# Layer-normalised graph attention with top-16 edge softmax and residual output

A Trainium2 kernel in raw Bass, and a series of changes to it. Each change is traced through the code, then its result is given.

The kernel normalises the node features into `H_table`, then walks B = 100 blocks of 125 nodes with their edges, and adds a residual at the end of each block. For each block Pool gathers up to 18 tiles of 128 source rows into one of four `Et` buffers by indirect DMA; the first 16 are always gathered, except that from block 1 on ACT's `share` copies tile 0 out of the previous block's buffer. PE expands node queries through one-hot matrices, DVE forms the edge scores, selects the best 16 per node and computes edge weights, and PE aggregates and projects in PSUM. Engines are ordered by `Line` semaphores, which count named steps per block, while the gathers are counted by `s_gp` and `s_g`, and `s_er` rises once a block.

## The inputs

The reference program's inputs, by name, type and shape:

~~~text
x: float32 [12500, 128]
src: int32 [200000]
dst: int32 [200000]
edge_weight: float32 [200000]
L0_gnn_W_self: float32 [128, 128]
L0_gnn_W_msg: float32 [128, 128]
L0_gnn_W_Q: float32 [128, 128]
L0_gnn_W_K: float32 [128, 128]
~~~

## The kernel

This version passes the check below. Parts that the changes do not touch are left out, as marked.

~~~python
import concourse.bass as bass
from concourse import mybir
from contextlib import ExitStack
class Line:
    def __init__(self, sem, names):
        self.sem, self.names = sem, names
        self.done = 0
    def mark(self, ins, b, name):
        at = b * len(self.names) + self.names.index(name)
        assert at == self.done, (b, name, self.done)
        self.done += 1
        ins.then_inc(self.sem, 1)
    def at(self, b, name):
        return b * len(self.names) + self.names.index(name) + 1
    def wait(self, eng, b, name):
        if b >= 0:
            eng.wait_ge(self.sem, self.at(b, name))
def gnn_kernel(nc, x, src, dst, ew, w_self, w_msg, w_q, w_k, out):
    f32, i32, bf16, i16 = mybir.dt.float32, mybir.dt.int32, mybir.dt.bfloat16, mybir.dt.int16
    ALU, ACT, AX = mybir.AluOpType, mybir.ActivationFunctionType, mybir.AxisListType
    N, D, M = 12500, 128, 200000
    NB, B = 125, 100
    T, TP, SLOT = 18, 18, 48
    DW = 3 * SLOT + 2
    CAP = T * 128
    RUN = 1600
    NR = M // RUN
    MP = M + CAP
    ROWS = 98
    SCALE = 1.0 / D ** 0.5
    NEG = -3.0e38
    TAKEN = -3.4e38
    LEAST = -2.0e38
    TINY = 1.0e-30
    EPS = 1e-5
    GG = [4, 4, 4, 2, 4]
    GQ = [4, 4, 4, 4, 2]
    OC = [0, 6, 12, 18]
    RED = [8, 10]
    GP = [5, 5, 4, 4]
    SURE = 16
    AHEAD = 8
    CH = [16, 16, 16, 14, 14, 12, 10]
    NCH = len(CH)
    C0 = [sum(CH[:c]) for c in range(NCH + 1)]
    RBC = 3
    CP = [4, 4, 4, 4, 4, 4, 3]
    H = nc.dram_tensor("H_table", [N, D], f32, kind="Internal").ap()
    D16 = nc.dram_tensor("D16_table", [1, MP], i16, kind="Internal").ap()
    META = nc.dram_tensor("META_table", [4, MP], f32, kind="Internal").ap()
    ctx = ExitStack()
    with ctx:
        def sb(name, shape, dt=f32):
            return ctx.enter_context(nc.sbuf_tensor(name, shape, dt))
        def pb(name):
            return ctx.enter_context(nc.psum_tensor(name, [128, 512], f32))
        def sem(name):
            return ctx.enter_context(nc.semaphore(name))
# ... lines 59 to 67 left out
        A = sb("A", [128, 128])
# ... lines 69 to 72 left out
        X = sb("X", [128, ROWS, 128])
# ... lines 74 to 101 left out
        MR = [sb(f"MR{q}", [128, 128]) for q in range(2)]
        dec_ = [sb(f"dec{q}", [128, TP]) for q in range(3)]
        idx = [sb(f"idx{q}", [128, TP], i32) for q in range(3)]
        dB = [a[:, 0:T * 64].bitcast(i16) for a in (rawt, ewtt)]
        hb = [sb(f"hb{q}", [128, 128]) for q in range(2)]
        xb = [sb(f"xb{q}", [128, 128]) for q in range(2)]
        hT = [sb(f"hT{q}", [128, 128]) for q in range(5)]
        G3 = [sb(f"G3{q}", [128, 3, 128], bf16) for q in range(2)]
        Gr = sb("Gr", [128, 128])
        Et = [sb(f"E{q}", [128, T * 128]) for q in range(2)] + [
            X[:, a:a + T, :].rearrange("p t d -> p (t d)") for a in (26, 26 + T)]
        P = X[:, 26 + 2 * T:26 + 3 * T, :].rearrange("p t d -> p (t d)")
        junk = X[:, 26 + 3 * T:26 + 4 * T, :].rearrange("p t d -> p (t d)")
        OT = [sb(f"OT{q}", [128, T, 128], bf16) for q in range(3)]
        O = [sb(f"O{q}", [128, T * 128], bf16) for q in range(3)]
# ... lines 117 to 137 left out
        DEG = sb("DEG", [128, B])
        CNT = sb("CNT", [128, B])
# ... lines 140 to 149 left out
        V = sb("V", [128, 3])
# ... lines 151 to 155 left out
        def weighted(b):
            return P if b < B - 1 else junk
        hot = X[:, 16, 0:B]
        hrow = X[0:1, 17:21, :].rearrange("p a b -> p (a b)")
# ... lines 160 to 162 left out
        FM = sb("FM", [128, 4])
# ... lines 164 to 167 left out
        FE, FOT, FO, GF, DG, FW, FP, UA, EQ, KP, CU = (X[:, k, :] for k in range(11))
        C1, C2 = X[:, 12:14, :].rearrange("p a b -> p (a b)"), X[:, 14:16, :].rearrange("p a b -> p (a b)")
        FC = 16 + 128
        pAW = pb("pAW")
        pA, pW = pAW[:, 0:128], pAW[:, 128:128 + 9 * T].rearrange("p (t i v) -> p t i v", i=3, v=3)
        pBC = pb("pBC")
        pB, pC = pBC[:, 0:128], pBC[:, 128:256]
        pG = [pb(f"pG{g}") for g in range(3)]
        pS = pb("pS")
# ... lines 177 to 180 left out
        def gx(g):
            return pG[g][:, :] if g < 3 else pS[:, 256:512] if g == 3 else pT[:, :]
        s_x = [sem(f"s_x{c}") for c in range(NCH)]
        s_w = sem("s_w")
        s_dst = sem("s_dst")
        s_src = sem("s_src")
        s_ew = sem("s_ew")
        s_io = sem("s_io")
        s_v = sem("s_v")
        s_a = sem("s_a")
        s_p = sem("s_p")
        s_run = sem("s_run")
        s_ht = sem("s_ht")
        s_mt = sem("s_mt")
        s_mr = [sem(f"s_mr{q}") for q in range(2)]
        s_db = [sem(f"s_db{q}") for q in range(2)]
        s_hb = [sem(f"s_hb{q}") for q in range(2)]
        s_xb = [sem(f"s_xb{q}") for q in range(2)]
        s_st = [sem(f"s_st{q}") for q in range(2)]
        s_g = sem("s_g")
        s_er = sem("s_er")
        s_gp = [sem(f"s_gp{k}") for k in range(AHEAD)]
        s_relay = sem("s_relay")
        s_fl = sem("s_fl")
        s_fg = sem("s_fg")
        s_tick = sem("s_tick")
        SEL = ["deg", "pen", "Shm", "Sl", "Sm", "m8a", "top", "mr1", "m8b", "thr", "cnt", "rec", "Vh", "Vr", "Vm", "Vl"]
        VM = Line(sem("VM"), [f"s{g}" for g in range(5)] + ["r0", "r1", "sd", "sh", "sr", "sm", "sl", "sw", "D"])
        VW = Line(sem("VW"), SEL + ["we", "dx", "ge", "gr", "w"])
        VF = Line(sem("VF"), ["fin"])
        VA = Line(sem("VA"), ["idx", "dec", "D01"])
        VB = Line(sem("VB"), ["Gr", "Gl"])
        VO = Line(sem("VO"), ["O0", "O1", "O2"])
        PG = Line(sem("PG"), ["Gx0", "Gx1", "Gx2", "Gx3"])
        PX = Line(sem("PX"), ["Gx4"])
        PT = Line(sem("PT"), [f"T{g}" for g in range(5)])
        PM = Line(sem("PM"), ["agg0", "agg1", "agg2", "agg3", "out"])
        PS_ = Line(sem("PSc"), ["Sc"])
        PW = Line(sem("PW"), ["Wx"])
        PA = Line(sem("PA"), ["mT"])
        PB = Line(sem("PB"), ["hT", "G"])
        LP = Line(sem("LP"), ["P2", "P3"])
        AC = Line(sem("AC"), ["cp"])
        AX_ = Line(sem("AX"), ["den"])
        AE = Line(sem("AE"), ["ed"])
        AT = Line(sem("AT"), [f"T{g}" for g in range(5)])
        AU = Line(sem("AU"), ["U"])
        AM = Line(sem("AM"), ["P0", "P1", "P2", "P3"])
        AB = Line(sem("AB"), ["hT", "Gh", "Gm"])
        g0 = [sum(GG[:g]) for g in range(5)]
        q0 = [sum(GQ[:g]) for g in range(5)]
        p0 = [sum(GP[:g]) for g in range(4)]
        def landed(eng, b, t):
            if b >= 0:
                k = t % AHEAD
                eng.wait_ge(s_gp[k], 16 * ((1 if k < 2 else 2) * b + t // AHEAD + (0 if k == 1 else 1)))
        class Once:
            def __init__(self, sm, names):
                self.sem, self.names, self.done = sm, names, 0
            def mark(self, ins, name):
                assert self.names[self.done] == name, (name, self.names[self.done])
                self.done += 1
                ins.then_inc(self.sem, 1)
            def wait(self, eng, name):
                eng.wait_ge(self.sem, self.names.index(name) + 1)
        vn = ["zero", "ident", "identb", "mr0", "rawd", "neq", "val", "scan", "c1", "winr", "win", "wini",
              "ctmp", "carry", "stt"]
        for c in range(NCH + 1):
            if c < NCH:
                vn += [f"{k}{c}" for k in ("bn", "sum", "dif", "mean", "sq", "m2", "var")]
            if c > 0:
# ... lines 252 to 257 left out
        VS = Once(s_v, vn)
        AS = Once(s_a, ["dec", "d16", "srcf", "A", "WsT", "WmT"] + ["sq0"] + [f"{k}{c - 1 + (k == 'sq')}" for c in range(1, NCH) for k in ("sq", "h")] + [f"h{NCH - 1}"])
        PS = Once(s_p, ["smp", "A", "WsT", "WmT", "last", "rb"])
        IO = Once(s_io, ["iota", "pidx", "boff", "boffp", "thr", "eid", "cmask", "pad", "pad16", "slot"] +
# ... lines 262 to 265 left out
        first = 127 * ROWS - tail
        nht = sum(2 + (max(C0[c], first) < C0[c + 1]) for c in range(NCH))
        dst2 = dst.rearrange("(p r) -> p r", r=RUN)
        src2 = src.rearrange("(p r) -> p r", r=RUN)
        ew2 = ew.rearrange("(p r) -> p r", r=RUN)
        PARTS = [(0, 112), (112, 127)]
        R_ = slice(0, NB)
        def step(engine, fn, dmas=0):
            return ("step", engine, fn, dmas)
        def repeat(kind, steps):
            return (kind, None, steps, 0)
        def fetch(e, v):
            for k in (0, 1, 3):
                last = e.dma_start(FM[:, k:k + 1], META[k, bass.ds(v["e0"], 128)].rearrange("(p a) -> p a", a=1),
                                   allow_slow_non_contiguous=True).then_inc(s_fl, 16)
            return last
        SCORES = [
            step("SP", fetch, 3),
            step("DVE", lambda e, v: (e.tensor_copy(fidx[:, :], FM[:, 0:1]),
                                      e.tensor_tensor(fdl[:, :], FM[:, 1:2], bcol[:, :], ALU.subtract))[-1]),
            step("Pool", lambda e, v: e.indirect_dma_start(
                out=FE, out_offset=None, in_=H,
                in_offset=bass.IndirectOffsetOnAxis(ap=fidx[:, 0:1], axis=0)).then_inc(s_fg, 16), 1),
            step("DVE", lambda e, v: e.tensor_scalar(FOT, iota[:, :], fdl[:, 0:1], None, ALU.is_equal)),
            step("PE", lambda e, v: e.transpose(pA[R_, 0:128], FOT[:, R_], ident[:, :])),
            step("ACT", lambda e, v: e.activation(FO[R_, :], pA[R_, 0:128], ACT.Copy)),
            step("PE", lambda e, v: e.matmul(pB[:, 0:128], lhsT=FO[R_, :], rhs=GF[R_, :], start=True, stop=True)),
            step("DVE", lambda e, v: e.tensor_tensor_reduce(out=DG, in0=FE, in1=pB[:, 0:128], scale=1.0, scalar=0.0,
# ... lines 294 to 300 left out
        BEST = [
            step("DVE", lambda e, v: e.max(v8[R_, 0:8], C1[R_, 0:FC])),
            step("DVE", lambda e, v: e.match_replace(C2[R_, 0:FC], v8[R_, 0:8], C1[R_, 0:FC], TAKEN)),
            step("DVE", lambda e, v: e.max(v8[R_, 8:16], C2[R_, 0:FC])),
            step("DVE", lambda e, v: e.tensor_copy(C1[R_, 0:16], v8[R_, 0:16])),
        ]
        MIX = [
            step("DVE", lambda e, v: (e.scalar_tensor_tensor(EQ[R_, :], C1[R_, 16:FC], v8[R_, 15:16], FO[R_, :], ALU.is_equal, ALU.mult),
                                      e.tensor_scalar(KP[R_, :], C1[R_, 16:FC], v8[R_, 15:16], None, ALU.is_gt))[-1]),
            step("DVE", lambda e, v: e.tensor_tensor_scan(CU[R_, :], EQ[R_, :], EQ[R_, :], tie[R_, 0:1], ALU.add, ALU.max)),
            step("DVE", lambda e, v: e.tensor_copy(tie[R_, 0:1], CU[R_, 127:128])),
            step("DVE", lambda e, v: e.scalar_tensor_tensor(EQ[R_, :], CU[R_, :], tie[R_, 1:2], EQ[R_, :], ALU.is_le, ALU.mult)),
# ... lines 313 to 315 left out
            step("PE", lambda e, v: e.transpose(pB[:, R_], FW[R_, :], ident[R_, R_])),
            step("ACT", lambda e, v: e.activation(FP[:, R_], pB[:, R_], ACT.Copy)),
            step("PE", lambda e, v: e.matmul(pU[:, R_], lhsT=FE, rhs=FP[:, R_], start=True, stop=True)),
            step("DVE", lambda e, v: e.tensor_tensor(UA[:, R_], UA[:, R_], pU[:, R_], ALU.add)),
        ]
        HEAVY = [
            step("SP", lambda e, v: (e.dma_start(hb[0][R_, :], H[bass.ds(v["b"] * NB, NB), :]).then_inc(s_fl, 16),
                                     e.dma_start(xb[0][R_, :], x[bass.ds(v["b"] * NB, NB), :]).then_inc(s_fl, 16)), 2),
            step("DVE", lambda e, v: (e.memset(UA, 0.0), e.memset(C1[:, 0:16], NEG), e.memset(tie[:, 0:1], 0.0),
                                      e.tensor_copy(bcol[:, :], boff[:, bass.ds(v["b"], 1)]))[-1]),
            step("PE", lambda e, v: e.transpose(pB[:, R_], hb[0][R_, :], ident[R_, R_])),
            step("ACT", lambda e, v: e.activation(hT[0][:, R_], pB[:, R_], ACT.Copy)),
# ... lines 328 to 339 left out
            step("DVE", lambda e, v: e.scalar_tensor_tensor(ob[0][R_, :], pO[R_, :], 0.0, xb[0][R_, :], ALU.max, ALU.add)),
            step("SP", lambda e, v: e.dma_start(out[bass.ds(v["b"] * NB, NB), :], ob[0][R_, :]).then_inc(s_fl, 16), 1),
        ]
        FLAGS = [
# ... lines 344 to 360 left out
        CLOSE = [step("SP", None)]
        def relay(eng, me):
            place, mine = eng.alloc_register(f"place_{me}"), eng.alloc_register(f"mine_{me}")
            eng.reg_mov(place, 1)
            eng.reg_mov(mine, 0)
            v = {}
            def held(sm, value):
                eng.wait_ge(sm, value)
                eng.sem_inc(s_tick, 1)
            def walk(steps):
                behind = 0
                for kind, engine, what, dmas in steps:
                    if kind == "edges":
                        eng.reg_add(place, place, behind)
                        behind = 0
                        with eng.Fori(v["r0"], v["r1"], 128) as e0:
                            v["e0"] = e0
                            walk(what)
                        continue
                    if engine == me:
                        if behind:
                            eng.reg_add(place, place, behind)
                        behind = 0
                        held(s_relay, place)
                        if what is None:
                            eng.sem_inc(s_relay, 1)
                            behind += 1
                            continue
                        ins = what(eng, v)
                        if dmas > 0:
                            eng.reg_add(mine, mine, 16 * dmas)
                            held(s_fl if me == "SP" else s_fg, mine)
                            eng.sem_inc(s_relay, 1)
                        else:
                            ins.then_inc(s_relay, 1)
                    behind += 1
                if behind:
                    eng.reg_add(place, place, behind)
            def general():
                walk(CLOSE)
                held(s_relay, place)
                some = eng.value_load(hint[0:1, B:B + 1], min_val=0, max_val=B)
                with eng.If(some > 0):
                    with eng.Fori(0, B) as b:
                        v["b"] = b
                        this = eng.value_load(hint[0:1, bass.ds(b, 1)], min_val=0, max_val=1)
                        with eng.If(this > 0):
                            v["r0"] = eng.value_load(rbrow[0:1, bass.ds(b, 1)], min_val=0, max_val=M)
                            v["r1"] = eng.value_load(rbrow[0:1, bass.ds(b + 1, 1)], min_val=0, max_val=M)
                            walk(HEAVY)
            return walk, general
        block = ctx.enter_context(nc.Block())
        @block.sync
        def _(eng):
# ... lines 415 to 426 left out
            def put(row, tile):
                eng.dma_start(META[row, 0:M].rearrange("(p r) -> p r", r=RUN), tile).then_inc(s_mt, 16)
# ... lines 429 to 441 left out
            def meta(b):
                q = b % 2
                PA.wait(eng, b - 2, "mT")
                r = eng.value_load(alrow[0:1, b:b + 1], min_val=0, max_val=M)
                for k in range(4):
                    eng.dma_start(MR[q][32 * k:32 * k + T, :],
                                  META[k, bass.ds(r, CAP)].rearrange("(t e) -> t e", e=128)).then_inc(s_mr[q], 16)
            def spread(b):
                q = b % 2
                VO.wait(eng, b - 2, "O2")
                r = eng.value_load(alrow[0:1, b:b + 1], min_val=0, max_val=M)
                eng.dma_start(dB[q][:, :], D16[0:1, bass.ds(r, CAP)].to_broadcast([128, CAP])).then_inc(s_db[q], 16)
            def load_h(b):
                q = b % 2
                PB.wait(eng, b - 2, "hT")
                eng.dma_start(hb[q][0:NB, :], H[b * NB:(b + 1) * NB, :]).then_inc(s_hb[q], 16)
            def load_x(b):
                q = b % 2
                VF.wait(eng, b - 2, "fin")
                eng.dma_start(xb[q][0:NB, :], x[b * NB:(b + 1) * NB, :]).then_inc(s_xb[q], 16)
            def store(b):
                VF.wait(eng, b, "fin")
                eng.dma_start(out[b * NB:(b + 1) * NB, :], ob[b % 2][0:NB, :]).then_inc(s_st[b % 2], 16)
            for c in range(NCH):
                a, z = C0[c], C0[c + 1]
                AS.wait(eng, f"h{c}")
                IO.wait(eng, f"h{c}")
                for p, q in PARTS:
                    eng.dma_start(hr[p:q, a:z, :], X[p:q, a:z, :]).then_inc(s_ht, 16)
                lo = max(a, first)
                if lo < z:
                    eng.dma_start(H[tail + lo:tail + z, :].rearrange("(p r) d -> p r d", p=1), X[127:128, lo:z, :]).then_inc(s_ht, 16)
# ... lines 474 to 508 left out
        def _(eng):
            small = dict(allow_small_or_imprecise_dtypes=True)
            IO.mark(eng.iota(iota[:, :], pattern=[[1, 128]], base=0, channel_multiplier=0, **small), "iota")
            IO.mark(eng.iota(pidx[:, :], pattern=[[0, 1]], base=0, channel_multiplier=1, **small), "pidx")
            IO.mark(eng.iota(boff[:, :], pattern=[[NB, B]], base=0, channel_multiplier=0, **small), "boff")
            IO.mark(eng.iota(boffp[:, :], pattern=[[NB, B]], base=0, channel_multiplier=1, **small), "boffp")
            IO.mark(eng.iota(thr[:, :], pattern=[[0, 1]], base=0, channel_multiplier=NB, **small), "thr")
            IO.mark(eng.iota(eid, pattern=[[1, RUN]], base=0, channel_multiplier=RUN, **small), "eid")
            IO.mark(eng.iota(cmask[:, :], pattern=[[-1, NR]], base=0, channel_multiplier=1, **small), "cmask")
            VS.wait(eng, "wini")
            eng.indirect_dma_start(out=wrun, out_offset=None, in_=dst2,
                                   in_offset=bass.IndirectOffsetOnAxis(ap=wini[:, 0:1], axis=0)).then_inc(s_run, 16)
            IO.mark(eng.iota(pad[:, :], pattern=[[0, CAP]], base=0, channel_multiplier=-1, **small), "pad")
            IO.mark(eng.iota(pad16[:, :], pattern=[[0, CAP]], base=-1, channel_multiplier=0, **small), "pad16")
            VS.wait(eng, "stt")
            IO.mark(eng.tensor_tensor(stt[:, :], eid, stt[:, :], ALU.subtract), "slot")
            for c in range(NCH):
                VS.wait(eng, f"nmr{c}")
                for r in range(C0[c], C0[c] + CP[c]):
                    last = eng.tensor_scalar(X[:, r, :], X[:, r, :], rstd[:, r:r + 1], nmr[:, r:r + 1], ALU.mult, ALU.add)
                IO.mark(last, f"n{c}")
                IO.wait(eng, f"n{c}")
                rows = X[:, C0[c]:C0[c] + CP[c], :]
                IO.mark(eng.tensor_scalar(rows, rows, 0.0, None, ALU.max), f"h{c}")
            VS.wait(eng, "cp")
            VS.wait(eng, "zero")
            eng.wait_ge(s_ht, 16 * nht)
            def gather(b, t, signal):
                q = b % 4
                return eng.indirect_dma_start(
                    out=Et[q][:, t * 128:(t + 1) * 128], out_offset=None, in_=H,
                    in_offset=bass.IndirectOffsetOnAxis(ap=idx[b % 3][:, t:t + 1], axis=0)).then_inc(signal, 16)
            total = eng.alloc_register("total")
            eng.reg_mov(total, 0)
            def edges_of(b):
                r0 = eng.value_load(alrow[0:1, b:b + 1], min_val=0, max_val=M)
                r1 = eng.value_load(alrow[0:1, b + 1:b + 2], min_val=0, max_val=M)
                return eng.snap(r1 - r0, min_val=0, max_val=M)
            n = edges_of(0)
            for b in range(B):
                VA.wait(eng, b, "idx")
                PM.wait(eng, b - 4, "agg3")
                if b == 2:
                    VS.wait(eng, "zero2")
                AC.wait(eng, b - 4, "cp")
                for t in range(SURE, T):
                    with eng.If(n > (t - 1) * 128):
                        gather(b, t, s_g)
                        eng.reg_add(total, total, 16)
                eng.reg_add(total, total, 16)
                for t in range(1 if b else 0, SURE):
                    if t in (AHEAD, AHEAD + 1) and b > 0:
                        landed(eng, b - 1, t)
                    elif t >= AHEAD and t != AHEAD + 1:
                        landed(eng, b, t - AHEAD)
                    elif t < AHEAD and t != 1:
                        landed(eng, b - 1, t + AHEAD)
                    if t == 5:
                        eng.wait_ge(s_g, total)
                        eng.sem_inc(s_er, 1)
                    gather(b, t, s_g if t == 1 else s_gp[t % AHEAD])
                if b + 1 < B:
                    n = edges_of(b + 1)
            walk, general = relay(eng, "Pool")
            walk(FLAGS)
            general()
        @block.vector
        def _(eng):
            for q in range(2):
                eng.memset(Et[q][:, 16 * 128:], 0.0)
            eng.memset(zc[:, :], 0.0)
            eng.memset(epsc[:, :], EPS)
            eng.memset(ones[:, :], 1.0)
            eng.memset(s[:, :], 0.0)
            eng.memset(Dm[:, :, 3 * SLOT:], 1.0)
            VS.mark(eng.memset(rawi[0:1, 0:1], -1), "zero")
            IO.wait(eng, "pidx")
            VS.mark(eng.tensor_scalar(ident[:, :], iota[:, :], pidx[:, 0:1], None, ALU.is_equal), "ident")
            VS.mark(eng.tensor_scalar(identb[:, :], iota[:, :], pidx[:, 0:1], None, ALU.is_equal), "identb")
# ... lines 588 to 597 left out
            VS.wait(eng, "val")
            VS.mark(eng.tensor_tensor_scan(stt[:, :], neq, neq, 0.0, ALU.max, ALU.max), "scan")
            PS.wait(eng, "smp")
            VS.mark(eng.tensor_scalar(wjunk[:, 0:NR], pG[0][:, 0:NR], thr[:, 0:1], 0.0, ALU.is_lt, ALU.add,
                                      accum_out=cnt1[:, :]), "c1")
            VS.wait(eng, "c1")
            VS.mark(eng.tensor_scalar(win[:, :], cnt1[:, :], -1.0, 0.0, ALU.add, ALU.max), "winr")
            VS.wait(eng, "winr")
            VS.mark(eng.tensor_scalar(rb[:, :], win[:, :], float(RUN), None, ALU.mult), "win")
# ... lines 607 to 609 left out
            VS.wait(eng, "ctmp")
            VS.mark(eng.tensor_reduce(carry[:, :], ctmp[:, :], AX.X, ALU.max), "carry")
            VS.wait(eng, "carry")
            VS.mark(eng.tensor_scalar(stt[:, :], stt[:, :], carry[:, 0:1], None, ALU.max), "stt")
            def stats(c):
                a, z = C0[c], C0[c + 1]
# ... lines 616 to 629 left out
            def norms(c):
                a, z = C0[c], C0[c + 1]
                AS.wait(eng, f"sq{c}")
                VS.mark(eng.reciprocal(rstd[:, a:z], rstd[:, a:z]), f"rstd{c}")
                VS.wait(eng, f"rstd{c}")
                VS.mark(eng.scalar_tensor_tensor(nmr[:, a:z], mean[:, a:z], -1.0, rstd[:, a:z], ALU.mult, ALU.mult), f"nmr{c}")
            for c in range(NCH + 1):
# ... lines 637 to 647 left out
                if c == RBC + 1:
# ... lines 649 to 656 left out
                    VS.wait(eng, "step")
                    VS.mark(eng.tensor_scalar(cprow[:, 1:B + 1], cprow[:, 1:B + 1], (T - 1) * 128, None, ALU.min), "cp")
            R = slice(0, NB)
            def own(line, b, name, ins):
                line.mark(ins, b, name)
                line.wait(eng, b, name)
            def prep_meta(b):
                q = b % 3
                PA.wait(eng, b, "mT")
                yield VA.mark(eng.tensor_copy(idx[q][:, :], pA[:, 0:TP]), b, "idx")
                yield VA.mark(eng.tensor_copy(dec_[q][:, :], pA[:, 96:96 + TP]), b, "dec")
                yield VA.mark(eng.tensor_tensor(D01[q][:, :, :], iota[:, 0:SLOT].unsqueeze(1).to_broadcast([128, T, SLOT]),
                                                pA[:, 64:64 + TP].unsqueeze(2).to_broadcast([128, T, SLOT]),
                                                ALU.is_equal), b, "D01")
            def rest_of_g(b):
                AB.wait(eng, b, "Gh")
                VB.wait(eng, b - 1, "Gl")
                yield VB.mark(eng.tensor_tensor(Gr[R, :], pB[R, :], G3[b % 2][R, 0, :], ALU.subtract), b, "Gr")
                AB.wait(eng, b, "Gm")
                yield VB.mark(eng.tensor_tensor(G3[b % 2][R, 2, :], Gr[R, :], G3[b % 2][R, 1, :], ALU.subtract), b, "Gl")
            def nodes_of(b):
                q = b % 2
                eng.wait_ge(s_db[q], 16 * (b // 2 + 1))
                PW.wait(eng, b - 3, "Wx")
                for k in range(3):
                    yield VO.mark(eng.tensor_scalar(O[b % 3][:, OC[k] * 128:OC[k + 1] * 128], dB[q][:, OC[k] * 128:OC[k + 1] * 128],
                                                    boffp[:, b:b + 1], None, ALU.is_equal), b, f"O{k}")
            def finish(b):
                q = b % 2
                PM.wait(eng, b, "out")
                eng.wait_ge(s_xb[q], 16 * (b // 2 + 1))
                if b >= 2:
                    eng.wait_ge(s_st[q], 16 * (b // 2))
                yield VF.mark(eng.scalar_tensor_tensor(ob[q][R, :], pO[R, :], 0.0, xb[q][R, :], ALU.max, ALU.add), b, "fin")
            def scores(b):
                for g in range(5):
                    if g == 0:
                        eng.wait_ge(s_er, b + 1)
                    for t in range(max(g0[g], 0 if b == 0 else 2), min(g0[g] + GG[g], SURE)):
                        if t != 1:
                            landed(eng, b, t)
                    if g < 4:
                        PG.wait(eng, b, f"Gx{g}")
                    else:
                        PX.wait(eng, b, "Gx4")
                    c0, n = g0[g] * 128, GG[g] * 128
                    if g == 3:
                        PS_.wait(eng, b - 1, "Sc")
                    yield VM.mark(eng.tensor_tensor(junk[:, c0:c0 + n], Et[b % 4][:, c0:c0 + n], gx(g)[:, 0:n], ALU.mult), b, f"s{g}")
                t = 0
                for k in range(2):
                    n = RED[k]
                    VM.wait(eng, b, "s1" if k == 0 else "s4")
                    yield VM.mark(eng.tensor_reduce(s[:, t:t + n], junk[:, t * 128:(t + n) * 128].rearrange("p (t d) -> p t d", d=128),
                                                    AX.X, ALU.add), b, f"r{k}")
                    t += n
# ... lines 713 to 725 left out
            def spread_scores(b):
                PS_.wait(eng, b - 1, "Sc")
                VM.wait(eng, b, "sw")
                eng.tensor_tensor(DmW[:, :, 0:SLOT], D01[b % 3][:, :, :],
                                  pHM.unsqueeze(2).to_broadcast([128, T, SLOT]), ALU.mult)
                yield
                yield VM.mark(eng.tensor_tensor(Dm[:, :, 2 * SLOT:3 * SLOT], D01[b % 3][:, :, :],
                                                pL.unsqueeze(2).to_broadcast([128, T, SLOT]), ALU.mult), b, "D")
            def choose(b):
                def sel(name, ins):
                    VW.mark(ins, b, name)
                def after(name):
                    VW.wait(eng, b, name)
# ... lines 739 to 748 left out
                after("Sm")
                yield sel("m8a", eng.max(v8[R, 0:8], Sm[R, :]))
                after("m8a")
                yield sel("top", eng.tensor_scalar(V[R, 0:1], v8[R, 0:1], -1.0, None, ALU.mult))
                yield sel("mr1", eng.match_replace(S2[R, :], v8[R, 0:8], Sm[R, :], TAKEN))
                after("mr1")
                yield sel("m8b", eng.max(v8[R, 8:16], S2[R, :]))
                after("m8b")
                yield sel("thr", eng.tensor_scalar(V[R, 1:2], v8[R, 15:16], LEAST, TINY, ALU.max, ALU.subtract))
                after("thr")
                yield sel("cnt", eng.tensor_scalar(over[R, :], Sm[R, :], V[R, 1:2], 0.0, ALU.is_ge, ALU.add,
# ... lines 760 to 770 left out
            def weights(b):
                eng.wait_ge(PW.sem, PW.at(b, "Wx"))
                yield VW.mark(eng.tensor_reduce(we[:, :, :], pW.rearrange("p t i v -> p t v i"), AX.X, ALU.add), b, "we")
                VW.wait(eng, b, "we")
                yield VW.mark(eng.tensor_tensor(dx[:, :], sd[b % 2][:, :], we[:, :, 0], ALU.add), b, "dx")
                yield VW.mark(eng.tensor_tensor(ge[:, :], sd[b % 2][:, :], we[:, :, 1], ALU.is_ge), b, "ge")
                VW.wait(eng, b, "ge")
                yield VW.mark(eng.tensor_tensor(gr[:, :], ge[:, :], we[:, :, 2], ALU.mult), b, "gr")
                eng.wait_ge(AE.sem, AE.at(b, "ed"))
                AM.wait(eng, b - 1, "P3")
                VW.wait(eng, b, "gr")
                yield VW.mark(eng.tensor_tensor(w[:, :], gr[:, :], ed[:, :], ALU.mult), b, "w")
            def run(*parts):
                parts = list(parts)
                while parts:
                    parts = [p for p in parts if next(p, "end") != "end"]
            def then(*parts):
                for p in parts:
                    yield from p
            def some(b, part):
                return part(b) if 0 <= b < B else iter(())
            run(prep_meta(0))
            run(prep_meta(1))
# ... lines 794 to 799 left out
            for b in range(B + 2):
# ... lines 801 to 803 left out
                now = then(some(b, scores), some(b, split_scores))
                for _ in range(3 if b < B else 0):
                    next(now)
                run(now, picks, some(b + 2, prep_meta))
# ... lines 808 to 811 left out
                if b == B:
                    eng.sem_inc(s_relay, 1)
                    walk(FLAGS[:2])
                    c = b - 1
                    VW.wait(eng, c, "w")
                    for g in (2, 3):
                        for t in range(p0[g], p0[g] + GP[g]):
                            last = eng.tensor_scalar(weighted(c)[:, t * 128:t * 128 + NB], OT[c % 3][:, t, 0:NB], w[:, t:t + 1], None, ALU.mult)
                        LP.mark(last, 0, f"P{g}")
                    run(some(b - 2, finish))
                    walk(FLAGS[2:])
                else:
                    run(some(b - 2, finish))
                run(later_g)
# ... lines 826 to 828 left out
        def _(eng):
# ... lines 830 to 832 left out
            VS.wait(eng, "rawd")
            AS.mark(eng.activation(dst16[:, :], rawd[:, 1:], ACT.Copy), "d16")
            eng.wait_ge(s_src, 16)
            AS.mark(eng.activation(srcf, srci, ACT.Copy), "srcf")
            PS.wait(eng, "A")
            AS.mark(eng.activation(A[:, :], pB, ACT.Copy, scale=SCALE), "A")
            PS.wait(eng, "WmT")
            AS.mark(eng.activation(WsT[:, :], pA, ACT.Copy), "WsT")
            AS.mark(eng.activation(WmT[:, :], pT[:, 0:128], ACT.Copy), "WmT")
            for c in range(NCH + 1):
                if c < NCH:
                    a, z = C0[c], C0[c + 1]
                    VS.wait(eng, f"var{c}")
                    AS.mark(eng.activation(rstd[:, a:z], var[:, a:z], ACT.Sqrt, bias=epsc[:, :], scale=1.0 / D), f"sq{c}")
                if c > 0:
                    VS.wait(eng, f"nmr{c - 1}")
                    for r in range(C0[c - 1] + CP[c - 1], C0[c]):
                        last = eng.activation(X[:, r, :], X[:, r, :], ACT.Relu, bias=nmr[:, r:r + 1], scale=rstd[:, r:r + 1])
                    AS.mark(last, f"h{c - 1}")
            def turn(b):
                PM.wait(eng, b - 5, "out")
                eng.wait_ge(PB.sem, PB.at(b, "hT"))
                AB.mark(eng.activation(hT[b % 5][:, 0:NB], pC[:, 0:NB], ACT.Copy), b, "hT")
            def split(b):
                q = b % 2
                eng.wait_ge(PB.sem, PB.at(b, "G"))
                PG.wait(eng, b - 2, "Gx3")
                PX.wait(eng, b - 2, "Gx4")
                AB.mark(eng.activation(G3[q][0:NB, 0, :], pB[0:NB, :], ACT.Copy), b, "Gh")
            def split_rest(b):
                VB.wait(eng, b, "Gr")
                AB.mark(eng.activation(G3[b % 2][0:NB, 1, :], Gr[0:NB, :], ACT.Copy), b, "Gm")
            def turned_nodes(b, g):
                eng.wait_ge(PT.sem, PT.at(b, f"T{g}"))
                AT.mark(eng.activation(OT[b % 3][:, q0[g]:q0[g] + GQ[g], :].rearrange("p t n -> p (t n)"),
                                       pT[:, 0:GQ[g] * 128], ACT.Copy), b, f"T{g}")
            def share(b):
                for t in range(SURE - AHEAD, SURE):
                    landed(eng, b - 1, t)
                eng.wait_ge(s_er, b)
                PM.wait(eng, b - 4, "agg3")
                at = eng.value_load(cprow[0:1, b:b + 1], min_val=0, max_val=(T - 1) * 128)
                AC.mark(eng.activation(Et[b % 4][:, 0:128], Et[(b - 1) % 4][:, bass.ds(at, 128)], ACT.Copy), b - 1, "cp")
            VS.wait(eng, "cp")
            def mixed(b):
                PM.wait(eng, b, "agg3")
                AU.mark(eng.activation(Us[:, 0:NB], pU[:, 0:NB], ACT.Copy), b, "U")
            def best(b):
                eng.wait_ge(VW.sem, VW.at(b, "m8b"))
                AX_.mark(eng.activation(ex[0:NB, 0:16], v8[0:NB, :], ACT.Exp, bias=V[0:NB, 0:1], accum_out=den[0:NB, :]), b, "den")
            def above(b):
                eng.wait_ge(VW.sem, VW.at(b, "dx"))
                AE.mark(eng.activation(ed[:, :], dx[:, :], ACT.Exp), b, "ed")
            def shares_of(c, g):
                for t in range(p0[g], p0[g] + GP[g]):
                    last = eng.activation(weighted(c)[:, t * 128:t * 128 + NB], OT[c % 3][:, t, 0:NB], ACT.Copy, scale=w[:, t:t + 1])
                AM.mark(last, c, f"P{g}")
            for b in range(2):
# ... lines 891 to 895 left out
            for b in range(B + 2):
# ... lines 897 to 916 left out
                if 0 <= c < B:
                    above(c)
                    VW.wait(eng, c, "w")
                    if c < B - 1:
                        PM.wait(eng, c - 1, "agg3")
                for g in range(4):
                    if 0 <= c < B and (c < B - 1 or g < 2):
                        shares_of(c, g)
            walk, general = relay(eng, "ACT")
# ... lines 926 to 928 left out
        def _(eng):
# ... lines 930 to 942 left out
            def prep_a(b):
                q = b % 2
                eng.wait_ge(s_mr[q], 64 * (b // 2 + 1))
                VA.wait(eng, b - 1, "D01")
                PA.mark(eng.transpose(pA, MR[q][:, :], ident[:, :]), b, "mT")
            def turn(b):
                q = b % 2
                eng.wait_ge(s_hb[q], 16 * (b // 2 + 1))
                VB.wait(eng, b - 1, "Gr")
                PB.mark(eng.transpose(pC[:, 0:NB], hb[q][0:NB, :], ident[0:NB, 0:NB]), b, "hT")
            def project(b):
                AB.wait(eng, b, "hT")
                PB.mark(eng.matmul(pB[0:NB, :], lhsT=hT[b % 5][:, 0:NB], rhs=A[:, :], start=True, stop=True), b, "G")
            def expand(b, g):
                for k in range(GG[g]):
                    t = g0[g] + k
                    for i in range(3):
                        last = eng.matmul(gx(g)[:, k * 128:(k + 1) * 128], lhsT=O[b % 3][0:NB, t * 128:(t + 1) * 128],
                                          rhs=G3[b % 2][0:NB, i, :], start=(i == 0), stop=(i == 2))
                return last
            def turn_nodes(b, g):
                if g == 0:
                    VM.wait(eng, b - 1, "s4")
                else:
                    AT.wait(eng, b, f"T{g - 1}")
                for k in range(GQ[g]):
                    t = q0[g] + k
                    last = eng.matmul(pT[:, k * 128:(k + 1) * 128], lhsT=O[b % 3][0:NB, t * 128:(t + 1) * 128],
                                      rhs=identb[0:NB, :], start=True, stop=True)
                PT.mark(last, b, f"T{g}")
            def output(d):
                AU.wait(eng, d, "U")
                eng.matmul(pO[0:NB, :], lhsT=hT[d % 5][:, 0:NB], rhs=WsT[:, :], start=True, stop=False)
                PM.mark(eng.matmul(pO[0:NB, :], lhsT=Us[:, 0:NB], rhs=WmT[:, :], start=False, stop=True), d, "out")
            def gather_weights(b):
                VW.wait(eng, b, "Vl")
                VW.wait(eng, b - 1, "we")
                for t in range(T):
                    last = eng.matmul(pW[:, t, :, :].rearrange("p i v -> p (i v)"), lhsT=O[b % 3][0:NB, t * 128:(t + 1) * 128],
                                      rhs=V3[0:NB, :, :].rearrange("p i v -> p (i v)"), start=True, stop=True)
                PW.mark(last, b, "Wx")
            def aggregate(d):
                VF.wait(eng, d - 1, "fin")
                for g in range(4):
                    if d < B - 1 or g < 2:
                        AM.wait(eng, d, f"P{g}")
                    else:
                        LP.wait(eng, 0, f"P{g}")
                    for t in range(p0[g], p0[g] + GP[g]):
                        last = eng.matmul(pU[:, 0:NB], lhsT=Et[d % 4][:, t * 128:(t + 1) * 128], rhs=weighted(d)[:, t * 128:t * 128 + NB],
                                          start=(t == 0), stop=(t == T - 1))
                    PM.mark(last, d, f"agg{g}")
            def scatter_scores(b):
                VM.wait(eng, b, "D")
                for t in range(T):
                    last = eng.matmul(pS[:, 0:3 * SLOT + 1], lhsT=OT[b % 3][:, t, :], rhs=Dm[:, t, 0:3 * SLOT + 1], start=(t == 0), stop=(t == T - 1))
                PS_.mark(last, b, "Sc")
# ... lines 1000 to 1056 left out
_INS = ["x", "src", "dst", "edge_weight", "L0_gnn_W_self", "L0_gnn_W_msg", "L0_gnn_W_Q", "L0_gnn_W_K"]
def kernel(**inputs):
# ... lines 1059 to 1064 left out
    for name in _INS:
        a = _np.ascontiguousarray(inputs[name])
        arrays[f"in_{name}"] = a
        args.append(nc.dram_tensor(f"in_{name}", a.shape, _mybir.dt.from_np(a.dtype), kind="ExternalInput").ap())
    args.append(nc.dram_tensor("out_0", (12500, 128), _mybir.dt.float32, kind="ExternalOutput").ap())
# ... lines 1070 to 1073 left out
~~~

## The check

Each version is built for the chip and then run in the instruction-level simulator with its race detector on. The run must end, and the outputs must be finite and agree with the reference within bounds. A version can fail by a data race (a PSUM bank conflict among them), a semaphore race, a deadlock, NaN or inf, wrong values, a read of memory that it has not written, or a refusal by the build. The simulator fills memory that was never written with NaN and refuses most reads of bytes that still belong to an earlier tile.

## Change 1, to the kernel above

~~~diff
--- before.py
+++ after.py
@@ -39,7 +39,7 @@
     RED = [8, 10]
     GP = [5, 5, 4, 4]
     SURE = 16
-    AHEAD = 8
+    AHEAD = 4
     CH = [16, 16, 16, 14, 14, 12, 10]
     NCH = len(CH)
     C0 = [sum(CH[:c]) for c in range(NCH + 1)]
@@ -233,7 +233,7 @@
         def landed(eng, b, t):
             if b >= 0:
                 k = t % AHEAD
-                eng.wait_ge(s_gp[k], 16 * ((1 if k < 2 else 2) * b + t // AHEAD + (0 if k == 1 else 1)))
+                eng.wait_ge(s_gp[k], 16 * ((3 if k < 2 else 4) * b + t // AHEAD + (0 if k == 1 else 1)))
         class Once:
             def __init__(self, sm, names):
                 self.sem, self.names, self.done = sm, names, 0
@@ -552,20 +552,21 @@
                     VS.wait(eng, "zero2")
                 AC.wait(eng, b - 4, "cp")
                 for t in range(SURE, T):
+                    landed(eng, b - 1, t - AHEAD)
                     with eng.If(n > (t - 1) * 128):
                         gather(b, t, s_g)
                         eng.reg_add(total, total, 16)
                 eng.reg_add(total, total, 16)
                 for t in range(1 if b else 0, SURE):
-                    if t in (AHEAD, AHEAD + 1) and b > 0:
-                        landed(eng, b - 1, t)
-                    elif t >= AHEAD and t != AHEAD + 1:
-                        landed(eng, b, t - AHEAD)
-                    elif t < AHEAD and t != 1:
-                        landed(eng, b - 1, t + AHEAD)
-                    if t == 5:
+                    if t < AHEAD:
+                        landed(eng, b - 1, SURE - AHEAD + t)
+                    elif t == AHEAD and b > 0:
+                        landed(eng, b - 1, SURE - AHEAD)
+                    elif t == AHEAD + 1:
                         eng.wait_ge(s_g, total)
                         eng.sem_inc(s_er, 1)
+                    else:
+                        landed(eng, b, t - AHEAD)
                     gather(b, t, s_g if t == 1 else s_gp[t % AHEAD])
                 if b + 1 < B:
                     n = edges_of(b + 1)
~~~

AHEAD drops from 8 to 4, landed counts three or four gathers a block on each s_gp[k], and Pool's waits before its gathers are rewritten to match. Two things are to be checked: whether each s_gp[k] has at most one gather in flight whenever a count on it is awaited, and whether the landed waits in share(b) for the last four sure tiles, with s_er, cover all of Et[(b - 1) % 4].

With `AHEAD = 4`, `s_gp[0]` carries tiles 0, 4, 8, 12 in block 0 and 4, 8, 12 later. `s_gp[1]` carries 5, 9, 13, because tile 1 signals `s_g`, and the other two carry four tiles each. Through block b that is 3b + 4, 3b + 3 and 4b + 4 gathers, which is what `landed` computes for tiles 12, 13, 14 and 15. At t = 1, 2 and 3 Pool awaits tiles 13, 14 and 15 of block b - 1. At t = 4 it awaits tile 12 of that block, or tile 0 in block 0, and from t = 6 tile t - 4. Tile 5 stands behind the wait at t = 1. Each gather is thus issued after its predecessor on the semaphore landed.

`share(b)` awaits tiles 12 to 15 of block b - 1. Pool issued each of those only after the tile four before it on the same semaphore had landed, and so on back, so tiles 2 to 11 have landed too. Tiles 1, 16 and 17 are in `total`, awaited at t = 5 before `s_er` becomes b. Tile 0 precedes tile 4 on `s_gp[0]` in block 0 and is ACT's own copy afterwards. All eighteen tiles are covered.

Verdict: it passes the check.

Result: the version passed the check.

## Change 2, to the kernel above

~~~diff
--- before.py
+++ after.py
@@ -557,11 +557,9 @@
                         eng.reg_add(total, total, 16)
                 eng.reg_add(total, total, 16)
                 for t in range(1 if b else 0, SURE):
-                    if t in (AHEAD, AHEAD + 1) and b > 0:
-                        landed(eng, b - 1, t)
-                    elif t >= AHEAD and t != AHEAD + 1:
-                        landed(eng, b, t - AHEAD)
-                    elif t < AHEAD and t != 1:
+                    if t >= AHEAD and t != AHEAD + 1:
+                        landed(eng, b - 1 if t == AHEAD and b else b, t - AHEAD if t > AHEAD or b == 0 else AHEAD)
+                    elif t != 1:
                         landed(eng, b - 1, t + AHEAD)
                     if t == 5:
                         eng.wait_ge(s_g, total)
~~~

The three branches that choose Pool's landed wait before each gather are folded into two. Two things are to be checked: whether the wait at t == AHEAD for b > 0 names the gather last issued on s_gp[0], and whether the count that the second branch awaits on s_gp[1] at t == AHEAD + 1 is reached by gathers already issued.

For t == AHEAD and b > 0 the test `t > AHEAD or b == 0` is false, so the call becomes `landed(eng, b - 1, AHEAD)`. `s_gp[0]` carries tiles 0 and 8 in block 0 and tile 8 in each later block, so tile 8 of block b - 1 is its last gather, number b + 1. The count is 16 * ((b - 1) + 1 + 1), which matches.

At t = 9 the first test fails and `elif t != 1` holds, so Pool calls `landed(eng, b - 1, 17)`. The formula takes k = 1 and awaits 16 * ((b - 1) + 2 + 0) = 16 * (b + 1). `s_gp[1]` receives one gather a block, tile 9, so blocks up to b - 1 supply 16 * b.

Block 0 emits no wait. In block 1 Pool needs 32 while the semaphore can reach 16. The gather that would add the rest is tile 9 of block 1, which Pool issues behind this very wait. `scores(1)` awaits the same 32 in its third group, so `s4` of block 1 is never marked, and PE's `turn_nodes(2, 0)` waits on it. Nothing can move.

Verdict: it deadlocks.

Result: the version deadlocked.

~~~text
DeadlockException: Deadlock detected!
simulate(): machine quiescent with 41 timeline(s) still parked — deadlock:
  core 0 I-15592: parked on SemWait { wait: SyncWait { sync_type: semaphore, id: 131, ant_name: Some("s_gp1"), wait_mode: sem_ge_imm, wait_value: Some(32), wait_reg: None }, receive_overhead_ns: 11 }
  core 0 I-26531: parked on SemWait { wait: SyncWait { sync_type: semaphore, id: 150, ant_name: Some("PT"), wait_mode: sem_ge_imm, wait_value: Some(11), wait_reg: None }, receive_overhead_ns: 8 }
  core 0 I-26534: parked on DeviceAcquire { device: Engine { engine: Activation, component: WAIT_STAGE }, role: OTHER, parts: DeviceParts { mask: 65535, mode: 0 } }
  core 0 I-33758: parked on DeviceAcquire { device: Engine { engine: PE, component: WAIT_STAGE }, role: OTHER, parts: DeviceParts { mask: 65535, mode: 0 } }
[cut]
~~~

## Change 3, on top of change 1

~~~diff
--- before.py
+++ after.py
@@ -39,7 +39,7 @@
     RED = [8, 10]
     GP = [5, 5, 4, 4]
     SURE = 16
-    AHEAD = 4
+    HALF = 8
     CH = [16, 16, 16, 14, 14, 12, 10]
     NCH = len(CH)
     C0 = [sum(CH[:c]) for c in range(NCH + 1)]
@@ -197,9 +197,10 @@
         s_hb = [sem(f"s_hb{q}") for q in range(2)]
         s_xb = [sem(f"s_xb{q}") for q in range(2)]
         s_st = [sem(f"s_st{q}") for q in range(2)]
-        s_g = sem("s_g")
+        s_g = [sem(f"s_g{q}") for q in range(2)]
         s_er = sem("s_er")
-        s_gp = [sem(f"s_gp{k}") for k in range(AHEAD)]
+        s_gp = [sem(f"s_gp{k}") for k in range(2)]
+        s_gl = sem("s_gl")
         s_relay = sem("s_relay")
         s_fl = sem("s_fl")
         s_fg = sem("s_fg")
@@ -230,10 +231,8 @@
         g0 = [sum(GG[:g]) for g in range(5)]
         q0 = [sum(GQ[:g]) for g in range(5)]
         p0 = [sum(GP[:g]) for g in range(4)]
-        def landed(eng, b, t):
-            if b >= 0:
-                k = t % AHEAD
-                eng.wait_ge(s_gp[k], 16 * ((3 if k < 2 else 4) * b + t // AHEAD + (0 if k == 1 else 1)))
+        def but_last(b, k):
+            return 16 * (7 * (b + 1) - (b if k == 0 else 0))
         class Once:
             def __init__(self, sm, names):
                 self.sem, self.names, self.done = sm, names, 0
@@ -533,11 +532,11 @@
             VS.wait(eng, "cp")
             VS.wait(eng, "zero")
             eng.wait_ge(s_ht, 16 * nht)
-            def gather(b, t, signal):
+            def gather(b, t, landed):
                 q = b % 4
                 return eng.indirect_dma_start(
                     out=Et[q][:, t * 128:(t + 1) * 128], out_offset=None, in_=H,
-                    in_offset=bass.IndirectOffsetOnAxis(ap=idx[b % 3][:, t:t + 1], axis=0)).then_inc(signal, 16)
+                    in_offset=bass.IndirectOffsetOnAxis(ap=idx[b % 3][:, t:t + 1], axis=0)).then_inc(landed, 16)
             total = eng.alloc_register("total")
             eng.reg_mov(total, 0)
             def edges_of(b):
@@ -551,25 +550,26 @@
                 if b == 2:
                     VS.wait(eng, "zero2")
                 AC.wait(eng, b - 4, "cp")
+                for t in range(1 if b else 0, HALF - 1):
+                    gather(b, t, s_gp[0])
+                    if t == 2 and b > 0:
+                        eng.wait_ge(s_g[0], total)
+                        eng.sem_inc(s_er, 1)
+                gather(b, HALF - 1, s_gl)
+                eng.wait_ge(s_gp[0], but_last(b, 0))
+                for t in range(HALF, SURE - 1):
+                    gather(b, t, s_gp[1])
+                gather(b, SURE - 1, s_g[0])
+                eng.reg_add(total, total, 16)
                 for t in range(SURE, T):
-                    landed(eng, b - 1, t - AHEAD)
                     with eng.If(n > (t - 1) * 128):
-                        gather(b, t, s_g)
+                        gather(b, t, s_g[0])
                         eng.reg_add(total, total, 16)
-                eng.reg_add(total, total, 16)
-                for t in range(1 if b else 0, SURE):
-                    if t < AHEAD:
-                        landed(eng, b - 1, SURE - AHEAD + t)
-                    elif t == AHEAD and b > 0:
-                        landed(eng, b - 1, SURE - AHEAD)
-                    elif t == AHEAD + 1:
-                        eng.wait_ge(s_g, total)
-                        eng.sem_inc(s_er, 1)
-                    else:
-                        landed(eng, b, t - AHEAD)
-                    gather(b, t, s_g if t == 1 else s_gp[t % AHEAD])
                 if b + 1 < B:
                     n = edges_of(b + 1)
+                eng.wait_ge(s_gp[1], but_last(b, 1))
+            eng.wait_ge(s_g[0], total)
+            eng.sem_inc(s_er, 1)
             walk, general = relay(eng, "Pool")
             walk(FLAGS)
             general()
@@ -691,11 +691,13 @@
                 yield VF.mark(eng.scalar_tensor_tensor(ob[q][R, :], pO[R, :], 0.0, xb[q][R, :], ALU.max, ALU.add), b, "fin")
             def scores(b):
                 for g in range(5):
-                    if g == 0:
+                    if g < 2:
+                        eng.wait_ge(s_gp[0], but_last(b, 0))
+                        eng.wait_ge(s_gl, 16 * (b + 1))
+                    elif g == 2:
+                        eng.wait_ge(s_gp[1], but_last(b, 1))
+                    else:
                         eng.wait_ge(s_er, b + 1)
-                    for t in range(max(g0[g], 0 if b == 0 else 2), min(g0[g] + GG[g], SURE)):
-                        if t != 1:
-                            landed(eng, b, t)
                     if g < 4:
                         PG.wait(eng, b, f"Gx{g}")
                     else:
@@ -868,8 +870,6 @@
                 AT.mark(eng.activation(OT[b % 3][:, q0[g]:q0[g] + GQ[g], :].rearrange("p t n -> p (t n)"),
                                        pT[:, 0:GQ[g] * 128], ACT.Copy), b, f"T{g}")
             def share(b):
-                for t in range(SURE - AHEAD, SURE):
-                    landed(eng, b - 1, t)
                 eng.wait_ge(s_er, b)
                 PM.wait(eng, b - 4, "agg3")
                 at = eng.value_load(cprow[0:1, b:b + 1], min_val=0, max_val=(T - 1) * 128)
~~~

The rotating landed semaphores give way to s_gp[0] and s_gp[1] per half block, s_gl for tile 7, and s_g[0] for tiles 15 to 17, with s_er raised one block later. Two things are to be checked: whether tile 7, signalled on s_gl, has landed before share reads Et behind s_er alone, and whether Pool can reach the s_er increment that scores(b) awaits without needing that scores(b) to finish.

After `gather(b, HALF - 1, s_gl)` Pool issues tiles 8 to 14 on `s_gp[1]` and ends the block waiting for `but_last(b, 1)` = 16 * 7(b + 1), every increment issued there. The Trainium skill's page "DMA: Bandwidth & Descriptors" states that a DMA from GpSimd posts an increment from all 16 engines, each landing only after every earlier write of its engine. That full count therefore covers tile 7. Tiles 0 to 6 have their own wait, and tiles 15 to 17 are in `total`, awaited in block b + 1, or after the loop for the last block, before `s_er` becomes b + 1. `share(b + 1)` waits for that value.

`scores(b)` needs `s_er >= b + 1` from its fourth group on. Pool first needs `idx` of block b + 1, marked beside `scores(b - 1)` or before the loop. It needs `agg3` of block b - 3, and `finish(b - 3)` awaited the later `out` of that block before `scores(b)` began. `cp` of block b - 3 comes from `share(b - 2)`, which awaits `s_er >= b - 2` and `agg3` of block b - 6. Apart from the one-time `zero2`, Pool's other waits are on its own gathers.

Verdict: it passes the check.

Result: the version passed the check.

## Change 4, on top of change 3

~~~diff
--- before.py
+++ after.py
@@ -39,7 +39,7 @@
     RED = [8, 10]
     GP = [5, 5, 4, 4]
     SURE = 16
-    HALF = 8
+    PARTS_G = [(0, 4), (4, 8), (8, 12), (12, 16)]
     CH = [16, 16, 16, 14, 14, 12, 10]
     NCH = len(CH)
     C0 = [sum(CH[:c]) for c in range(NCH + 1)]
@@ -199,8 +199,8 @@
         s_st = [sem(f"s_st{q}") for q in range(2)]
         s_g = [sem(f"s_g{q}") for q in range(2)]
         s_er = sem("s_er")
-        s_gp = [sem(f"s_gp{k}") for k in range(2)]
-        s_gl = sem("s_gl")
+        s_gp = [sem(f"s_gp{k}") for k in range(4)]
+        s_gl = [sem(f"s_gl{k}") for k in range(3)]
         s_relay = sem("s_relay")
         s_fl = sem("s_fl")
         s_fg = sem("s_fg")
@@ -231,8 +231,8 @@
         g0 = [sum(GG[:g]) for g in range(5)]
         q0 = [sum(GQ[:g]) for g in range(5)]
         p0 = [sum(GP[:g]) for g in range(4)]
-        def but_last(b, k):
-            return 16 * (7 * (b + 1) - (b if k == 0 else 0))
+        def first_three(b, k):
+            return 16 * (3 * (b + 1) - (b if k == 0 else 0))
         class Once:
             def __init__(self, sm, names):
                 self.sem, self.names, self.done = sm, names, 0
@@ -550,16 +550,15 @@
                 if b == 2:
                     VS.wait(eng, "zero2")
                 AC.wait(eng, b - 4, "cp")
-                for t in range(1 if b else 0, HALF - 1):
-                    gather(b, t, s_gp[0])
-                    if t == 2 and b > 0:
+                for k, (t0, t1) in enumerate(PARTS_G):
+                    for t in range(max(t0, 1 if b else 0), t1 - 1):
+                        gather(b, t, s_gp[k])
+                    if k == 0 and b > 0:
                         eng.wait_ge(s_g[0], total)
                         eng.sem_inc(s_er, 1)
-                gather(b, HALF - 1, s_gl)
-                eng.wait_ge(s_gp[0], but_last(b, 0))
-                for t in range(HALF, SURE - 1):
-                    gather(b, t, s_gp[1])
-                gather(b, SURE - 1, s_g[0])
+                    gather(b, t1 - 1, s_gl[k] if k < 3 else s_g[0])
+                    if k < 3:
+                        eng.wait_ge(s_gp[k], first_three(b, k))
                 eng.reg_add(total, total, 16)
                 for t in range(SURE, T):
                     with eng.If(n > (t - 1) * 128):
@@ -567,7 +566,7 @@
                         eng.reg_add(total, total, 16)
                 if b + 1 < B:
                     n = edges_of(b + 1)
-                eng.wait_ge(s_gp[1], but_last(b, 1))
+                eng.wait_ge(s_gp[3], first_three(b, 3))
             eng.wait_ge(s_g[0], total)
             eng.sem_inc(s_er, 1)
             walk, general = relay(eng, "Pool")
@@ -691,11 +690,9 @@
                 yield VF.mark(eng.scalar_tensor_tensor(ob[q][R, :], pO[R, :], 0.0, xb[q][R, :], ALU.max, ALU.add), b, "fin")
             def scores(b):
                 for g in range(5):
-                    if g < 2:
-                        eng.wait_ge(s_gp[0], but_last(b, 0))
-                        eng.wait_ge(s_gl, 16 * (b + 1))
-                    elif g == 2:
-                        eng.wait_ge(s_gp[1], but_last(b, 1))
+                    if g < 3:
+                        eng.wait_ge(s_gp[g], first_three(b, g))
+                        eng.wait_ge(s_gl[g], 16 * (b + 1))
                     else:
                         eng.wait_ge(s_er, b + 1)
                     if g < 4:
~~~

Each block's sure gathers are split into four parts, with all but the last of a part on s_gp[k] and its last on s_gl[k] or s_g[0]. Two things are to be checked: whether first_three(b, k) equals the gathers issued on s_gp[k] through block b, and whether a gather on s_gl[k] has landed before the next block issues another on that semaphore.

Part 0 puts tiles 0, 1, 2 on `s_gp[0]` in block 0 and tiles 1, 2 afterwards, because `max(t0, 1 if b else 0)` drops tile 0. That makes 3 + 2b gathers, and `first_three(b, 0)` is 16 * (3(b + 1) - b) = 16 * (2b + 3). Parts 1 to 3 issue three each per block, and the formula gives 48 * (b + 1). Pool awaits each count before the next block adds to that semaphore, so no later gather can fill it.

Tiles 3, 7 and 11 signal `s_gl[0]` to `s_gl[2]`, and all are issued ahead of tiles 12 to 14. The block ends with `eng.wait_ge(s_gp[3], first_three(b, 3))`, a full count. By the Trainium skill's page "DMA: Bandwidth & Descriptors", a GpSimd DMA posts from all 16 engines and each increment follows every earlier write of its engine. Tiles 3, 7, 11 and their own increments have therefore landed before block b + 1 reuses `s_gl[k]`. The same wait, with `total` for tiles 15 to 17, precedes `s_er` becoming b + 1, so `share` and groups 3 and 4 of `scores` read landed tiles.

Verdict: it passes the check.

Result: the version passed the check.

## Change 5, to the kernel above

~~~diff
--- before.py
+++ after.py
@@ -233,7 +233,7 @@
         def landed(eng, b, t):
             if b >= 0:
                 k = t % AHEAD
-                eng.wait_ge(s_gp[k], 16 * ((1 if k < 2 else 2) * b + t // AHEAD + (0 if k == 1 else 1)))
+                eng.wait_ge(s_gp[k], 16 * ((3 if k < 2 else 4) * b + t // AHEAD + (0 if k == 1 else 1)))
         class Once:
             def __init__(self, sm, names):
                 self.sem, self.names, self.done = sm, names, 0
~~~

In landed, the per-block multipliers of the awaited count become 3 and 4 in place of 1 and 2, while AHEAD stays 8. Two things are to be checked: whether the multiplier for each k equals the gathers that a block issues on s_gp[k], and whether Pool's waits before its own gathers ask only for counts that gathers already issued can reach.

`AHEAD` is 8, so after block 0 `s_gp[0]` receives tile 8 once a block and `s_gp[1]` tile 9 once, since tile 1 signals `s_g`. Each of the other six receives two gathers a block, tiles t and t + 8. `landed` now multiplies b by 3 and 4 where one and two gathers are issued. At b = 0 the product vanishes and the counts are right; from block 1 on each is 2b gathers too high.

Pool passes block 0, and in block 1 its waits up to t = 9 still name block 0. At t = 10 it calls `landed(eng, b, t - AHEAD)` for tile 2 of block 1, which asks 16 * (4 + 0 + 1) = 80 on `s_gp[2]`. Issued there are tiles 2 and 10 of block 0 and tile 2 of block 1, worth 48. The next gather on it is tile 10, behind this wait.

DVE passes `s_er >= 2`, raised at t = 5, and `scores(1)` then awaits the same 80 before its first product. Only Pool's gathers raise `s_gp[2]`, so both engines park, and PE's `turn_nodes(2, 0)` waits for `s4` of block 1 without end.

Verdict: it deadlocks.

Result: the version deadlocked.

~~~text
DeadlockException: Deadlock detected!
simulate(): machine quiescent with 41 timeline(s) still parked — deadlock:
  core 0 I-15581: parked on SemWait { wait: SyncWait { sync_type: semaphore, id: 132, ant_name: Some("s_gp2"), wait_mode: sem_ge_imm, wait_value: Some(80), wait_reg: None }, receive_overhead_ns: 11 }
  core 0 I-26531: parked on SemWait { wait: SyncWait { sync_type: semaphore, id: 150, ant_name: Some("PT"), wait_mode: sem_ge_imm, wait_value: Some(11), wait_reg: None }, receive_overhead_ns: 8 }
  core 0 I-26534: parked on DeviceAcquire { device: Engine { engine: Activation, component: WAIT_STAGE }, role: OTHER, parts: DeviceParts { mask: 65535, mode: 0 } }
  core 0 I-33758: parked on DeviceAcquire { device: Engine { engine: PE, component: WAIT_STAGE }, role: OTHER, parts: DeviceParts { mask: 65535, mode: 0 } }
[cut]
~~~

## Change 6, to the kernel above

~~~diff
--- before.py
+++ after.py
@@ -552,6 +552,7 @@
                     VS.wait(eng, "zero2")
                 AC.wait(eng, b - 4, "cp")
                 for t in range(SURE, T):
+                    landed(eng, b - 1, t - AHEAD)
                     with eng.If(n > (t - 1) * 128):
                         gather(b, t, s_g)
                         eng.reg_add(total, total, 16)
~~~

Pool gains a landed wait on tile t - AHEAD of the previous block before each conditional gather of tiles 16 and 17. Two things are to be checked: whether the counts it awaits on s_gp[0] and s_gp[1] are reached by gathers issued before block b, and whether no later gather on those semaphores is in flight when they are awaited.

`s_gp[0]` carries tiles 0 and 8 in block 0 and tile 8 in each later block, which is b + 1 gathers through block b - 1. For t = 16 the new line calls `landed(eng, b - 1, 8)`, which awaits 16 * ((b - 1) + 1 + 1) = 16 * (b + 1). `s_gp[1]` carries tile 9 alone, because tile 1 signals `s_g`, so b gathers precede block b. For t = 17 `landed(eng, b - 1, 9)` awaits 16 * ((b - 1) + 1 + 0) = 16 * b. Both counts come from gathers that Pool has already issued, so it cannot park on itself. In block 0 `landed` emits no wait.

The waits stand outside `eng.If`, ahead of the conditional gathers, and those signal `s_g`. From block 1 on, block b adds to the two semaphores only with tiles 8 and 9, in the loop below, at t = 8 and t = 9. There `landed(eng, b - 1, t)` awaits the same two counts once more. When the new waits run, each semaphore therefore has a single gather that can bring it to its count. `total` and the wait at `t == 5` keep their sums.

Verdict: it passes the check.

Result: the version passed the check.

## Change 7, to the kernel above

~~~diff
--- before.py
+++ after.py
@@ -39,7 +39,7 @@
     RED = [8, 10]
     GP = [5, 5, 4, 4]
     SURE = 16
-    AHEAD = 8
+    AHEAD = 4
     CH = [16, 16, 16, 14, 14, 12, 10]
     NCH = len(CH)
     C0 = [sum(CH[:c]) for c in range(NCH + 1)]
~~~

AHEAD becomes 4, so the gathers share four s_gp semaphores, while landed and Pool's wait branches keep their text. Two things are to be checked: whether the count that landed computes for (b, t) matches the gathers issued on s_gp[t % AHEAD] up to that one, and whether Pool's waits keep a second gather off a semaphore until the earlier one has landed.

`s_gp[0]` now carries tiles 0, 4, 8 and 12 in block 0, then 4, 8 and 12 in each later block. For block 0 `landed` counts correctly: tile 12 gives 16 * (0 + 3 + 1) = 64, the fourth gather. From block 1 on it is short, since tile 4 is the fifth gather while its count is 16 * (1 + 1 + 1) = 48.

In block 1 at t = 4 Pool takes `landed(eng, b - 1, t)`, which names tile 4 of block 0 and the count 32, passed long ago. Its gather waits since issuing tile 12 name tiles 9, 10, 11, 6 and 7 of block 0, all issued before tile 12. So tile 12 may still be in flight when tile 4 of block 1 goes out on the same semaphore.

Each gather's 16 arrives as separate increments from 16 DMA engines, so increments of both can add up to 64. `scores(0)` awaits 64 in its fourth group, and that wait may pass before tile 12 has landed, on a chip too. This is a semaphore race. The short counts begin with block 1, in Pool's waits from t = 6 and in `scores(1)`; the 64 awaited here is the right count for block 0.

Verdict: it fails with a semaphore race.

Result: the version failed with a semaphore race.

~~~text
SemaphoreRace: DVE (I-15544) waits for semaphore $130 s_gp0 >= 64, which can be met by Pool (I-5131) (incremented it to 64) and also by Pool (I-5196) (incremented it to 80): on hardware the wait may pass after either.
~~~

## Change 8, on top of change 3

~~~diff
--- before.py
+++ after.py
@@ -39,7 +39,7 @@
     RED = [8, 10]
     GP = [5, 5, 4, 4]
     SURE = 16
-    HALF = 8
+    PARTS_G = [(0, 4), (4, 8), (8, 12), (12, 16)]
     CH = [16, 16, 16, 14, 14, 12, 10]
     NCH = len(CH)
     C0 = [sum(CH[:c]) for c in range(NCH + 1)]
@@ -199,8 +199,8 @@
         s_st = [sem(f"s_st{q}") for q in range(2)]
         s_g = [sem(f"s_g{q}") for q in range(2)]
         s_er = sem("s_er")
-        s_gp = [sem(f"s_gp{k}") for k in range(2)]
-        s_gl = sem("s_gl")
+        s_gp = [sem(f"s_gp{k}") for k in range(4)]
+        s_gl = [sem(f"s_gl{k}") for k in range(3)]
         s_relay = sem("s_relay")
         s_fl = sem("s_fl")
         s_fg = sem("s_fg")
@@ -231,8 +231,8 @@
         g0 = [sum(GG[:g]) for g in range(5)]
         q0 = [sum(GQ[:g]) for g in range(5)]
         p0 = [sum(GP[:g]) for g in range(4)]
-        def but_last(b, k):
-            return 16 * (7 * (b + 1) - (b if k == 0 else 0))
+        def first_three(b, k):
+            return 16 * (3 * (b + 1) - (b if k == 0 else 0))
         class Once:
             def __init__(self, sm, names):
                 self.sem, self.names, self.done = sm, names, 0
@@ -550,16 +550,15 @@
                 if b == 2:
                     VS.wait(eng, "zero2")
                 AC.wait(eng, b - 4, "cp")
-                for t in range(1 if b else 0, HALF - 1):
-                    gather(b, t, s_gp[0])
-                    if t == 2 and b > 0:
+                for k, (t0, t1) in enumerate(PARTS_G):
+                    for t in range(max(t0, 1 if b else 0), t1 - 1):
+                        gather(b, t, s_gp[k])
+                    gather(b, t1 - 1, s_gl[k] if k < 3 else s_g[0])
+                    if k == 0 and b > 0:
                         eng.wait_ge(s_g[0], total)
                         eng.sem_inc(s_er, 1)
-                gather(b, HALF - 1, s_gl)
-                eng.wait_ge(s_gp[0], but_last(b, 0))
-                for t in range(HALF, SURE - 1):
-                    gather(b, t, s_gp[1])
-                gather(b, SURE - 1, s_g[0])
+                    if k < 3:
+                        eng.wait_ge(s_gp[k], first_three(b, k))
                 eng.reg_add(total, total, 16)
                 for t in range(SURE, T):
                     with eng.If(n > (t - 1) * 128):
@@ -567,7 +566,7 @@
                         eng.reg_add(total, total, 16)
                 if b + 1 < B:
                     n = edges_of(b + 1)
-                eng.wait_ge(s_gp[1], but_last(b, 1))
+                eng.wait_ge(s_gp[3], first_three(b, 3))
             eng.wait_ge(s_g[0], total)
             eng.sem_inc(s_er, 1)
             walk, general = relay(eng, "Pool")
@@ -691,11 +690,9 @@
                 yield VF.mark(eng.scalar_tensor_tensor(ob[q][R, :], pO[R, :], 0.0, xb[q][R, :], ALU.max, ALU.add), b, "fin")
             def scores(b):
                 for g in range(5):
-                    if g < 2:
-                        eng.wait_ge(s_gp[0], but_last(b, 0))
-                        eng.wait_ge(s_gl, 16 * (b + 1))
-                    elif g == 2:
-                        eng.wait_ge(s_gp[1], but_last(b, 1))
+                    if g < 3:
+                        eng.wait_ge(s_gp[g], first_three(b, g))
+                        eng.wait_ge(s_gl[g], 16 * (b + 1))
                     else:
                         eng.wait_ge(s_er, b + 1)
                     if g < 4:
~~~

The sure gathers are split into four parts on s_gp[k] and s_gl[k], with the s_g[0] wait and s_er increment placed after the first part's last gather. Two things are to be checked: whether that s_er increment certifies every tile of block b - 1 that share and scores read behind it, and whether first_three(b, k) equals the gathers issued on s_gp[k] through block b.

In block b > 0 Pool issues tiles 1 and 2 on `s_gp[0]` and tile 3 on `s_gl[0]`, all into `Et[b % 4]`, then waits for `total` and takes `s_er` to b. `total` holds only `s_g[0]` gathers, so it covers tiles 15 to 17 of block b - 1. The end of block b - 1 awaited `first_three(b - 1, 3)` for tiles 12 to 14, and the other three `s_gp` counts came earlier in it. Tiles 3, 7 and 11 were issued ahead of tile 14. The Trainium skill's page "DMA: Bandwidth & Descriptors" states that a GpSimd DMA posts from all 16 engines, each increment landing after every earlier write of its engine, so that full count covers them and their increments. `share(b)` and the last two groups of `scores(b - 1)` read landed tiles, and `s_gl[0]` is free for the new tile 3.

`s_gp[0]` gets three gathers in block 0 and two in each later block, and `first_three(b, 0)` is 16 * (2b + 3). The other three get three per block against 48 * (b + 1). Pool awaits each count before adding to that semaphore in the next block.

Verdict: it passes the check.

Result: the version passed the check.
